# A change to a kernel

A Trainium2 kernel in raw Bass. Each change is traced through the code before it is run; then its result is given, and at the end why.

## The inputs

From the reference program:

~~~python
kernel_name = 'mk_rec_standalone_d1_rec_r8_1d18ba'
~~~

The reference program's inputs, by name, type and shape:

~~~text
r_X: int32 [2048, 39]
L0_rec_emb_table: float32 [39000, 64]
L0_rec_WQ: float32 [3, 64, 64]
L0_rec_WK: float32 [3, 64, 64]
L0_rec_WV: float32 [3, 64, 64]
L0_rec_WR: float32 [3, 64, 64]
L0_rec_W1: float32 [2496, 512]
L0_rec_b1: float32 [512]
L0_rec_W2: float32 [512, 256]
L0_rec_b2: float32 [256]
L0_rec_W3: float32 [256, 1]
L0_rec_b3: float32 [1]
L0_rec_Wlin: float32 [2496, 1]
~~~

## The kernel

This version passes the check below.

~~~python
import itertools
from contextlib import ExitStack
import concourse.bass as bass
from concourse import mybir
F32 = mybir.dt.float32
F32R = mybir.dt.float32r
I32 = mybir.dt.int32
ALU = mybir.AluOpType
ACTF = mybir.ActivationFunctionType
AX = mybir.AxisListType
def autoint(nc, X, table, WQ, WK, WV, WR, W1, b1, W2, b2, W3, b3, Wlin, out):
    BATCH, F = X.shape
    VOCAB = table.shape[0] // F
    D = table.shape[1]
    L = WQ.shape[0]
    H = 2
    DH = D // H
    N1, N2 = W1.shape[1], W2.shape[1]
    TB = 128
    TILES = BATCH // TB
    NP = TB // 2
    UP = 8
    C = UP * F
    UL = NP // UP
    NU = L * UL
    TOTAL = TILES * NU
    XC = NP * F
    FC = (F + 1) // 2
    LASTW = (F - 2 * (FC - 1)) * D
    BK = 4
    NB = FC // BK
    ER = 10
    HF = H * F
    FOLDS = (F - 1).bit_length()
    KR = 64 + F
    W = 512
    KC = N1 // 128
    EAT = W - TB
    G = UP
    SR = 256
    YR = HF + D
    VS = 3
    PS = 2
    XS = 5
    EXP_AT, PV_AT, NEW_AT = 1, 2, 3
    LEAD = 2
    STEPS = TOTAL + NEW_AT + 1
    H1T_AT = FC - 1
    L2_PARTS = [range(0, KC // 2)] + [range(c, c + 1) for c in range(KC // 2, KC)]
    L2_AT = H1T_AT + 1
    CONVERT_AHEAD = 2
    CR = 3
    WS = 4
    L2_LAST = L2_AT + len(L2_PARTS) - 1
    SUM_AT = 0
    W3_AT = 2
    NEXT = 17
    FIELDS_AT = [2, 2, 2, 2, 2, 2, 2, 2, 1, 2, 0, 2, 0, 2, 2, 0, 2, 2, 2, 0, 2, 2, 2, 2]
    FIRST_FIELDS_AT = [10] + 9 * [2] + [1, 2, 1, 2, 2, 1, 2]
    SHUFFLE_AT = {8: 0, 10: 1, 12: 2, 15: 3, 19: 4}
    LAG = NU - NEXT
    GATHERED = list(itertools.accumulate(FIELDS_AT[NEXT:] + FIELDS_AT[:NEXT]))
    FIRST_GATHERED = list(itertools.accumulate(FIRST_FIELDS_AT))
    def chunk_steps(gathered, first, start):
        steps = []
        for n in range(FC):
            ready = first + next(i for i, done in enumerate(gathered) if done >= min(2 * n + 2, F)) + 1
            steps.append(max(ready, steps[-1] + 1 if steps else start))
        return steps
    CHUNK_STEPS = chunk_steps(GATHERED, -LAG, -3)
    FIRST_CHUNK_STEPS = chunk_steps(FIRST_GATHERED, 0, 0)
    def chunk_at(s):
        if s in FIRST_CHUNK_STEPS:
            return 1, FIRST_CHUNK_STEPS.index(s)
        for t in (s // NU + 1, s // NU + 2):
            at = s - (t - 1) * NU
            if 1 < t < TILES and at in CHUNK_STEPS:
                return t, CHUNK_STEPS.index(at)
        return None
    def fields_at(s):
        if s < len(FIRST_GATHERED):
            return 1, range(FIRST_GATHERED[s] - FIRST_FIELDS_AT[s], FIRST_GATHERED[s])
        t, i = (s + LAG) // NU + 1, (s + LAG) % NU
        n = FIELDS_AT[s % NU]
        return (t, range(GATHERED[i] - n, GATHERED[i])) if 1 < t < TILES else (t, range(0))
    ctx = ExitStack()
    with ctx:
        def sb(name, shape, dt=F32):
            return ctx.enter_context(nc.sbuf_tensor(name, shape, dt))
        def bank(name):
            return ctx.enter_context(nc.psum_tensor(name, [128, W], F32))
        def sem(name):
            return ctx.enter_context(nc.semaphore(name))
        ident = sb("ident", [128, 128])
        ones_c = sb("ones_c", [128, 1])
        w_hi = sb("w_hi", [128, L, 3 * 128], F32R)
        w_lo = sb("w_lo", [128, L, 3 * 128], F32R)
        w1_hi = sb("w1_hi", [128, FC, N1], F32R)
        w1_lo = sb("w1_lo", [128, FC, N1], F32R)
        w2 = sb("w2", [128, KC, N2])
        b1_b = sb("b1_b", [128, N1])
        b2_b = sb("b2_b", [128, N2])
        w3_b = sb("w3_b", [128, N2])
        b3_b = sb("b3_b", [128, 1])
        wl_in = sb("wl_in", [F, 2, D])
        wl = sb("wl", [128, F])
        idx_in = sb("idx_in", [128, TILES, F], I32)
        f_off = sb("f_off", [128, F], I32)
        idx_t = sb("idx_t", [128, 2, F], I32)
        emb = sb("emb", [128, ER, 2 * D])
        embT = sb("embT", [128, 2, FC, TB])
        c_hi = sb("c_hi", [128, CR, TB], F32R)
        c_lo = sb("c_lo", [128, CR, TB], F32R)
        xs = sb("xs", [128, 2, XC])
        w1_in = xs[:, 1, 0:WS * N1].rearrange("q (s n) -> q s n", n=N1)
        x_hi = sb("x_hi", [128, XS, C], F32R)
        x_lo = sb("x_lo", [128, XS, C], F32R)
        w_all = embT[:, 1].rearrange("q c b -> q (c b)")[:, 0:L * (3 * 128 + D)].rearrange("q (l c) -> q l c", l=L)
        yv = sb("yv", [128, L, UP, YR])
        v_sb = sb("v_sb", [KR, VS, H, G, DH])
        v_x = sb("v_x", [KR, VS, G, DH])
        mx = sb("mx", [KR, G, H])
        sd = sb("sd", [KR, G, H, F])
        pe_sb = sd
        den = sb("den", [KR, G, H])
        rd = sb("rd", [KR, G, H])
        pn = sb("pn", [KR, PS, G, H, 64])
        pt = sb("pt", [KR, G, 2, F])
        red = sb("red", [128, TILES * NP])
        w_in = red[0:D, 0:2 * L * D].rearrange("q (k d) -> q k d", d=D)
        wT = red[0:D, 2 * L * D:4 * L * D].rearrange("q (k d) -> q k d", d=D)
        h1 = sb("h1", [128, N1])
        h1T = sb("h1T", [128, KC, 128])
        h2 = sb("h2", [128, N2])
        h2w = sb("h2w", [128, N2])
        dnn = sb("dnn", [128, TILES])
        att_o = sb("att_o", [128, TILES])
        dnn_o = sb("dnn_o", [128, TILES])
        tot = sb("tot", [128, TILES])
        y_out = sb("y_out", [TILES, 128])
        X0, X1, Ob, Mb = (bank(n) for n in ("X0", "X1", "Ob", "Mb"))
        XB = [X0, X1]
        SV = ctx.enter_context(nc.psum_tensor("SV", [128, 4 * W], F32))
        sv_regions = SV[0:KR, :].rearrange("q (g w) -> q g w", w=SR)
        sv_scores = sv_regions[:, :, 0:HF].rearrange("q g (h f) -> q g h f", f=F)
        sv_values = sv_regions[:, :, HF:HF + D].rearrange("q g (h c) -> q h g c", c=DH)
        ld_w = sem("ld_w")
        ld_i = sem("ld_i")
        ld_d = sem("ld_d")
        pre_pool = sem("pre_pool")
        pre_dve = sem("pre_dve")
        pre_pe = sem("pre_pe")
        weights_ready = sem("weights_ready")
        ld_w1 = [sem(f"ld_w1_{k}") for k in range(WS)]
        w1_hi_ready = sem("w1_hi_ready")
        w1_lo_ready = sem("w1_lo_ready")
        c_hi_ready = sem("c_hi_ready")
        c_lo_ready = sem("c_lo_ready")
        idx_ready = sem("idx_ready")
        idx_copied = sem("idx_copied")
        gathered = [sem(f"gathered{k}") for k in range(2 * ER)]
        first_tr_ps = sem("first_tr_ps")
        first_embT = sem("first_embT")
        tr_ps = sem("tr_ps")
        embT_ready = sem("embT_ready")
        shuffled = sem("shuffled")
        l1_ps = sem("l1_ps")
        h1_ready = sem("h1_ready")
        h1T_ps = sem("h1T_ps")
        h1T_ready = sem("h1T_ready")
        l2_ps = sem("l2_ps")
        h2_ready = sem("h2_ready")
        h2w_ready = sem("h2w_ready")
        lin_mult = sem("lin_mult")
        lin_sum = sem("lin_sum")
        dchain = sem("dchain")
        xh_ready = sem("xh_ready")
        xl_ready = sem("xl_ready")
        y_ps = sem("y_ps")
        y_ready = sem("y_ready")
        sv_ps = sem("sv_ps")
        v_ready = sem("v_ready")
        v_moved = [sem(f"v_moved{k}") for k in range(VS)]
        mx_ready = sem("mx_ready")
        sd_ready = sem("sd_ready")
        e_ready = sem("e_ready")
        den_ready = sem("den_ready")
        rd_ready = sem("rd_ready")
        pn_ready = sem("pn_ready")
        t_ps = sem("t_ps")
        pt_ready = sem("pt_ready")
        o_ps = sem("o_ps")
        x_new = sem("x_new")
        fin_pe = sem("fin_pe")
        fin_dve = sem("fin_dve")
        fin_act = sem("fin_act")
        stored = sem("stored")
        LD_W = 16 * (2 + 2 * L + 2 * L + 2)
        LD_D = 16 * 5
        block = ctx.enter_context(nc.Block())
        def regions(j):
            return slice(j * (G // 2), (j + 1) * (G // 2))
        def landed(eng, t, f):
            at = f % (2 * ER)
            eng.wait_ge(gathered[at], 16 * (t * len(range(at, F, 2 * ER)) + f // (2 * ER) + 1))
        def chunk_count(t, n):
            return (t - 1) * FC + n + 1
        def layer_of(u):
            return (u % NU) // UL
        def tile_step(s):
            return s // NU, s % NU
        def outputs(u):
            return u // NU * (NU - UL) + min(u % NU + 1, NU - UL)
        def last_outputs(u):
            return u // NU * UL + max(u % NU + 1 - (NU - UL), 0)
        def x_buffer(l):
            return min(l, 1)
        def weighted_outputs(u):
            return xs[:, 1, layer_cols(u)].rearrange("q (p f) -> q p f", f=F)
        def converted_at(s):
            t, n = tile_step(s + CONVERT_AHEAD + 1)
            return (t, n) if n < FC and t < TILES else None
        def chunk_embedded(eng, t, n):
            if t > 0:
                eng.wait_ge(embT_ready, chunk_count(t, n))
            else:
                eng.wait_ge(first_embT, n // BK + 1)
        def layer_cols(u):
            return slice((u % UL) * C, (u % UL + 1) * C)
        def x_pair(u, e, p):
            at = (u % UL) * C + p * F
            return xs[64 * e:64 * e + D, x_buffer(layer_of(u)), at:at + F]
        def at_least(eng, semaphore, value):
            if value > 0:
                eng.wait_ge(semaphore, value)
        @block.sync
        def _(sp):
            sp.dma_start(idx_in[:], X.rearrange("(t p) f -> p t f", p=TB)).then_inc(ld_i, 16)
            sp.dma_start(w_in[:, 0:L, :], WQ.rearrange("l d c -> d l c")).then_inc(ld_w, 16)
            sp.dma_start(w_in[:, L:2 * L, :], WK.rearrange("l d c -> d l c")).then_inc(ld_w, 16)
            sp.wait_ge(pre_pool, 1)
            for l in range(L):
                for e in range(2):
                    lo = 64 * e
                    sp.dma_start(w_all[lo:lo + D, l, 256 + lo:256 + lo + D], WR[l]).then_inc(ld_w, 16)
                    sp.dma_start(w_all[lo:lo + D, l, 384:384 + D], WV[l]).then_inc(ld_w, 16)
            for e in range(2):
                sp.dma_start(wl_in[:, e, :], Wlin.rearrange("(f d) o -> f (d o)", f=F)).then_inc(ld_w, 16)
            sp.dma_start(w2[:], W2.rearrange("(c p) n -> p c n", p=128)).then_inc(ld_d, 16)
            sp.dma_start(b1_b[:], b1[None, :].to_broadcast([128, N1])).then_inc(ld_d, 16)
            sp.dma_start(b2_b[:], b2[None, :].to_broadcast([128, N2])).then_inc(ld_d, 16)
            sp.dma_start(w3_b[:], W3.rearrange("n o -> o n").to_broadcast([128, N2])).then_inc(ld_d, 16)
            sp.dma_start(b3_b[:], b3[None, :].to_broadcast([128, 1])).then_inc(ld_d, 16)
            for n in range(FC):
                w = LASTW if n == FC - 1 else 128
                at_least(sp, w1_lo_ready, n - WS + 1)
                sp.dma_start(w1_in[0:w, n % WS, :], W1[n * 128:n * 128 + w, :]).then_inc(ld_w1[n % WS], 16)
            for u in range(TOTAL):
                sp.wait_ge(v_ready, u + 1)
                for b in range(2):
                    lo, hi = 64 * b, 64 * (1 - b)
                    sp.dma_start(v_x[hi:hi + F, u % VS, :, :], v_sb[lo:lo + F, u % VS, 1 - b, :, :]).then_inc(v_moved[u % VS], 16)
            sp.wait_ge(fin_act, 1)
            sp.dma_start(out.rearrange("(t p) o -> t (p o)", p=128), y_out[:]).then_inc(stored, 16)
            sp.wait_ge(stored, 16)
        def shuffle(eng, t, k, e, odd):
            n = BK - 1 if odd and k == NB - 1 else BK
            src = embT[64 * odd:64 * odd + D, t % 2, k * BK:k * BK + n, NP * e:NP * (e + 1)]
            dst = xs[64 * e:64 * e + D, 0, :].rearrange("q (p f) -> q f p", f=F)
            f0 = 2 * BK * k + odd
            return eng.tensor_copy(dst[:, f0:f0 + 2 * (n - 1) + 1:2, :], src)
        @block.gpsimd
        def _(pool):
            nc.gpsimd.memset(w_all, 0.0).then_inc(pre_pool, 1)
            nc.gpsimd.iota(f_off[:], pattern=[[VOCAB, F]], base=0, channel_multiplier=0).then_inc(pre_pool, 1)
            nc.gpsimd.memset(ident[:], 0.0).then_inc(pre_pool, 1)
            pool.wait_ge(pre_pool, 3)
            nc.gpsimd.affine_select(out=ident[:], in_=ident[:], compare_op=ALU.not_equal, fill=1.0, base=0,
                                    pattern=[[-1, 128]], channel_multiplier=1).then_inc(pre_pool, 1)
            nc.gpsimd.memset(pn[:], 0.0).then_inc(pre_pool, 1)
            def gather(t, f):
                n = f // 2
                if f == 0:
                    nc.gpsimd.tensor_copy(idx_t[:, t % 2, :], idx_in[:, t, :]).then_inc(idx_copied, 1)
                    pool.wait_ge(idx_copied, t + 1)
                before = t * FC + n - ER
                if f % 2 == 0 and 0 <= before < FC:
                    pool.wait_ge(first_tr_ps, before // BK + 1)
                elif f % 2 == 0 and before >= FC:
                    pool.wait_ge(tr_ps, before - FC + 1)
                nc.gpsimd.indirect_dma_start(
                    out=emb[:, n % ER, f % 2 * D:(f % 2 + 1) * D], out_offset=None, in_=table,
                    in_offset=bass.IndirectOffsetOnAxis(ap=idx_t[:, t % 2, f:f + 1], axis=0),
                ).then_inc(gathered[f % (2 * ER)], 16)
            def shuffle_for(t, k):
                pool.wait_ge(embT_ready, (t - 1) * FC + BK * (k + 1))
                pool.wait_ge(sv_ps, 2 * ((t - 1) * NU + UL))
                pool.wait_ge(xl_ready, (t - 1) * NU + UL)
                for e in range(2):
                    for odd in range(2):
                        pool.wait_ge(shuffled, t * NB * 4 + k * 4 + e * 2 + odd)
                        shuffle(nc.gpsimd, t, k, e, odd).then_inc(shuffled, 1)
                pool.wait_ge(shuffled, t * NB * 4 + k * 4 + 4)
            pool.wait_ge(idx_ready, 1)
            for f in range(F):
                gather(0, f)
            pool.wait_ge(first_tr_ps, NB)
            for s in range(TOTAL):
                t, ts = tile_step(s)
                at_least(pool, o_ps, s - PV_AT)
                for f in fields_at(s)[1]:
                    gather(fields_at(s)[0], f)
                shuffles = ts in SHUFFLE_AT and t + 1 < TILES
                if shuffles:
                    for back in range(min(4, s + 1)):
                        for f in fields_at(s - back)[1]:
                            landed(pool, fields_at(s - back)[0], f)
                    shuffle_for(t + 1, SHUFFLE_AT[ts])
        @block.tensor
        def _(pe):
            pe.wait_ge(pre_pool, 5)
            pe.wait_ge(ld_w, LD_W)
            for k in range(2 * L):
                nc.tensor.transpose(X0[0:D, k * D:(k + 1) * D], w_in[:, k, :], ident[0:D, 0:D])
            nc.tensor.transpose(X1[0:128, 0:F], wl_in[:].rearrange("f e d -> f (e d)"),
                                ident[0:F, 0:F]).then_inc(pre_pe, 1)
            pe.wait_ge(pre_dve, 1)
            for l in range(L):
                for h in range(H):
                    for e in range(2):
                        last = nc.tensor.matmul([Ob, Mb][h][64 * e:64 * e + D, l * D:(l + 1) * D],
                                                wT[DH * h:DH * (h + 1), L + l, :],
                                                wT[DH * h:DH * (h + 1), l, :], start=True, stop=True)
            last.then_inc(pre_pe, 1)
            pe.wait_ge(weights_ready, 1)
            pe.wait_ge(ld_d, LD_D)
            def first_embedding(k):
                at_least(pe, first_embT, k)
                for c in range(BK):
                    n = k * BK + c
                    w = LASTW if n == FC - 1 else 128
                    for f in range(2 * n, min(2 * n + 2, F)):
                        landed(pe, 0, f)
                    last = nc.tensor.transpose(Mb[0:w, c * 128:(c + 1) * 128], emb[:, n % ER, 0:w], ident[:])
                last.then_inc(first_tr_ps, 1)
            def embedding(t, n, alone):
                w = LASTW if n == FC - 1 else 128
                for f in range(2 * n, min(2 * n + 2, F)):
                    landed(pe, t, f)
                at_least(pe, embT_ready, chunk_count(t, n) - 1)
                nc.tensor.matmul(Ob[0:w, EAT:EAT + TB], emb[:, n % ER, 0:w], ident[:], start=alone, stop=True,
                                 is_transpose=True, skip_group_check=True).then_inc(tr_ps, 1)
            def first_layer(t, n):
                i = t * FC + n
                pe.wait_ge(c_lo_ready, i + 1)
                if n == 0:
                    at_least(pe, h2_ready, t)
                nc.tensor.matmul(Mb[:], c_lo[:, i % CR, :], w1_hi[:, n, :], start=(n == 0), stop=False)
                nc.tensor.matmul(Mb[:], c_hi[:, i % CR, :], w1_lo[:, n, :], start=False, stop=False)
                return nc.tensor.matmul(Mb[:], c_hi[:, i % CR, :], w1_hi[:, n, :], start=False, stop=(n == FC - 1))
            def dense(t, s):
                if s < FC - 1:
                    last = first_layer(t, s + 1)
                    if s == FC - 2:
                        last.then_inc(l1_ps, 1)
                elif s == H1T_AT:
                    pe.wait_ge(h1_ready, t + 1)
                    for c in range(KC):
                        last = nc.tensor.transpose(Mb[:, c * 128:(c + 1) * 128], h1[:, c * 128:(c + 1) * 128], ident[:])
                    last.then_inc(h1T_ps, 1)
                elif s <= L2_LAST:
                    pe.wait_ge(h1T_ready, t + 1)
                    for c in L2_PARTS[s - L2_AT]:
                        last = nc.tensor.matmul(Mb[:, 0:N2], h1T[:, c, :], w2[:, c, :], start=(c == 0), stop=(c == KC - 1))
                    if s == L2_LAST:
                        last.then_inc(l2_ps, 1)
                elif t + 1 < TILES:
                    first_layer(t + 1, 0)
            def product(out_ps, l, at, slot):
                nc.tensor.matmul(out_ps, w_hi[:, l, at:at + 128], x_lo[:, slot, :], start=True, stop=False)
                nc.tensor.matmul(out_ps, w_lo[:, l, at:at + 128], x_hi[:, slot, :], start=False, stop=False)
                return nc.tensor.matmul(out_ps, w_hi[:, l, at:at + 128], x_hi[:, slot, :], start=False, stop=True)
            def transposes(u, j):
                for g in range(G // 2):
                    last = nc.tensor.transpose(XB[j][0:KR, g * 128:g * 128 + KR],
                                               pn[:, u % PS, j * (G // 2) + g, :, :].rearrange("q h f -> q (h f)")[:, 0:KR],
                                               ident[0:KR, 0:KR])
                last.then_inc(t_ps, 1)
            def scores(u):
                l = layer_of(u)
                for j in range(2):
                    if j == 0:
                        at_least(pe, v_ready, u)
                    for pp in range(2):
                        for e, b in ((0, 0), (1, 1), (0, 1), (1, 0)):
                            p = 4 * j + 2 * pp + b
                            at = ((2 * j + e) * 2 + pp) * SR
                            last = nc.tensor.matmul(SV[64 * b:64 * b + F, at:at + YR], x_pair(u, e, p),
                                                    yv[64 * e:64 * e + D, l, p, :],
                                                    start=True, stop=True, skip_group_check=True)
                    last.then_inc(sv_ps, 1)
            def attended(u):
                pe.wait_ge(v_moved[u % VS], 32 * (u // VS + 1))
                for p in range(UP):
                    j, pp, b = p // 4, p % 4 // 2, p % 2
                    if p % 4 == 0:
                        pe.wait_ge(pt_ready, 2 * u + j + 1)
                    for e in range(2):
                        g = (2 * j + e) * 2 + pp
                        for h in range(H):
                            lo, po = 64 * h, 64 * e + DH * h
                            v = v_sb[lo:lo + F, u % VS, h, g, :] if b == h else v_x[lo:lo + F, u % VS, g, :]
                            last = nc.tensor.matmul(Ob[po:po + DH, p * F:(p + 1) * F], v, pt[lo:lo + F, g, b, :],
                                                    start=False, stop=True, skip_group_check=True)
                last.then_inc(o_ps, 1)
            for k in range(NB):
                first_embedding(k)
            pe.wait_ge(first_embT, NB)
            pe.wait_ge(w1_lo_ready, FC)
            first_layer(0, 0)
            for s in range(STEPS):
                t, ts = tile_step(s)
                u = s - PV_AT
                if s < TOTAL:
                    pe.wait_ge(xl_ready, s + 1)
                    for h in range(H):
                        at_least(pe, pt_ready, 2 * (u - 1) + h + 1)
                        product(XB[h][:, 0:C], layer_of(s), h * 128, s % XS).then_inc(y_ps, 1)
                    dense(t, ts)
                if 0 < u <= TOTAL:
                    if layer_of(u - 1) == L - 1:
                        pe.wait_ge(lin_mult, last_outputs(u - 1))
                    else:
                        pe.wait_ge(x_new, outputs(u - 1))
                if 0 <= u < TOTAL:
                    if chunk_at(s - 1):
                        pe.wait_ge(embT_ready, chunk_count(*chunk_at(s - 1)))
                    product(Ob[:, 0:C], layer_of(u), 256, u % XS)
                if chunk_at(s):
                    embedding(*chunk_at(s), u < 0)
                if 0 <= u < TOTAL:
                    pe.wait_ge(pn_ready, u + 1)
                    for j in range(2):
                        pe.wait_ge(y_ready, min(2 * s + j + 1, 2 * TOTAL))
                        transposes(u, j)
                if s < TOTAL:
                    pe.wait_ge(y_ready, 2 * s + 2)
                    scores(s)
                if 0 <= u < TOTAL:
                    attended(u)
            pe.wait_ge(lin_sum, TILES * UL)
            for t in range(TILES):
                for e in range(2):
                    lo = 64 * e
                    last = nc.tensor.matmul(X0[lo:lo + NP, t:t + 1], red[lo:lo + D, t * NP:(t + 1) * NP],
                                            ones_c[lo:lo + D, :], start=True, stop=True)
            last.then_inc(fin_pe, 1)
            pe.wait_ge(fin_dve, 2)
            nc.tensor.transpose(X1[0:TILES, 0:128], tot[:], ident[:]).then_inc(fin_pe, 1)
        @block.scalar
        def _(act):
            def first_embedding(k):
                act.wait_ge(first_tr_ps, k + 1)
                n = BK - 1 if k == NB - 1 else BK
                last = nc.scalar.copy(embT[:, 0, k * BK:k * BK + n, :].rearrange("q c b -> q (c b)"), Mb[:, 0:n * 128])
                if n < BK:
                    last = nc.scalar.copy(embT[0:LASTW, 0, k * BK + n, :], Mb[0:LASTW, n * 128:])
                last.then_inc(first_embT, 1)
            def evacuate_embedding(t, n):
                w = LASTW if n == FC - 1 else 128
                act.wait_ge(tr_ps, chunk_count(t, n))
                nc.scalar.copy(embT[0:w, t % 2, n, :], Ob[0:w, EAT:EAT + TB]).then_inc(embT_ready, 1)
            def split_high(u):
                if u % NU < UL:
                    act.wait_ge(shuffled, (u // NU + 1) * NB * 4)
                else:
                    act.wait_ge(x_new, outputs(u - UL))
                at_least(act, o_ps, u - XS + 1)
                nc.scalar.copy(x_hi[:, u % XS, :], xs[:, x_buffer(layer_of(u)), layer_cols(u)]).then_inc(xh_ready, 1)
            def convert_high(t, n):
                i = t * FC + n
                w = LASTW if n == FC - 1 else 128
                chunk_embedded(act, t, n)
                if i >= CR:
                    at_least(act, o_ps, (i - CR) // FC * NU + (i - CR) % FC - PV_AT)
                    act.wait_ge(c_lo_ready, i - CR + 1)
                nc.scalar.copy(c_hi[0:w, i % CR, :], embT[0:w, t % 2, n, :]).then_inc(c_hi_ready, 1)
            act.wait_ge(weights_ready, 1)
            for k in range(NB):
                for n in range(k * BK, (k + 1) * BK):
                    w = LASTW if n == FC - 1 else 128
                    act.wait_ge(ld_w1[n % WS], 16 * (n // WS + 1))
                    nc.scalar.copy(w1_hi[0:w, n, :], w1_in[0:w, n % WS, :]).then_inc(w1_hi_ready, 1)
                first_embedding(k)
                if k == 0:
                    for n in range(CONVERT_AHEAD + 1):
                        convert_high(0, n)
            for u in range(LEAD):
                split_high(u)
            for s in range(STEPS):
                t, ts = tile_step(s)
                u = s - NEW_AT
                if 0 <= u < TOTAL and layer_of(u) < L - 1:
                    act.wait_ge(o_ps, u + 1)
                    if layer_of(u) == 0:
                        at_least(act, lin_sum, (u // NU - 1) * UL + u % UL + 1)
                    nc.scalar.activation(xs[:, 1, layer_cols(u)], Ob[:, 0:C], ACTF.Relu).then_inc(x_new, 1)
                if chunk_at(s - 1):
                    at_least(act, o_ps, s - PV_AT)
                    evacuate_embedding(*chunk_at(s - 1))
                if s + LEAD < TOTAL:
                    split_high(s + LEAD)
                if s < TOTAL:
                    at_least(act, sv_ps, 2 * s)
                    for h in range(H):
                        act.wait_ge(y_ps, 2 * s + h + 1)
                        nc.scalar.copy(yv[:, layer_of(s), :, h * F:(h + 1) * F],
                                       XB[h][:, 0:C].rearrange("q (p f) -> q p f", f=F)).then_inc(y_ready, 1)
                u = s - EXP_AT
                if 0 <= u < TOTAL:
                    at_least(act, pn_ready, u)
                    act.wait_ge(sd_ready, 2 * u + 2)
                    nc.scalar.activation(pe_sb[:], sd[:], ACTF.Exp).then_inc(e_ready, 1)
                    at_least(act, o_ps, u - VS + 1)
                    nc.scalar.copy(v_sb[:, u % VS, :, :, :], sv_values).then_inc(v_ready, 1)
                if s < TOTAL and ts == H1T_AT:
                    act.wait_ge(h1T_ps, t + 1)
                    nc.scalar.activation(h1T[:].rearrange("q k b -> q (k b)"), Mb[:], ACTF.Relu).then_inc(h1T_ready, 1)
                u = s - PV_AT
                if 0 <= u < TOTAL:
                    at_least(act, o_ps, u)
                    for j in range(2):
                        act.wait_ge(t_ps, 2 * u + j + 1)
                        nc.scalar.copy(pt[:, j * (G // 2):(j + 1) * (G // 2), :, :].rearrange("q g b f -> q (g b) f"),
                                       XB[j][0:KR, :].rearrange("q (n f) -> q n f", f=64)[:, :, 0:F]).then_inc(pt_ready, 1)
                if converted_at(s):
                    convert_high(*converted_at(s))
            act.wait_ge(fin_pe, 2)
            nc.scalar.activation(y_out[:], X1[0:TILES, 0:128], ACTF.Sigmoid).then_inc(fin_act, 1)
        @block.vector
        def _(dve):
            nc.vector.memset(SV[:], 0.0)
            nc.vector.memset(ones_c[:], 1.0)
            nc.vector.memset(w1_hi[LASTW:, FC - 1, :].bitcast(F32), 0.0)
            nc.vector.memset(w1_lo[LASTW:, FC - 1, :].bitcast(F32), 0.0)
            dve.wait_ge(ld_i, 16)
            dve.wait_ge(pre_pool, 2)
            nc.vector.tensor_tensor(idx_in[:], idx_in[:],
                                    f_off[:, None, :].to_broadcast([128, TILES, F]), ALU.add).then_inc(idx_ready, 1)
            dve.wait_ge(pre_pe, 1)
            nc.vector.tensor_copy(wl[:], X1[:, 0:F])
            nc.vector.tensor_copy(red[0:D, 2 * L * D:4 * L * D], X0[0:D, 0:2 * L * D]).then_inc(pre_dve, 1)
            for l in range(L):
                nc.vector.tensor_copy(yv[:, l, :, HF:YR], w_all[:, l:l + 1, 384:384 + D].to_broadcast([128, UP, D]))
            dve.wait_ge(pre_pe, 2)
            for e in range(2):
                lo = 64 * e
                for h in range(H):
                    last = nc.vector.tensor_copy(
                        w_all[lo:lo + D, :, h * 128 + lo:h * 128 + lo + D],
                        [Ob, Mb][h][lo:lo + D, 0:L * D].rearrange("q (l d) -> q l d", l=L))
            last.then_inc(dchain, 1)
            dve.wait_ge(dchain, 1)
            nc.vector.tensor_copy(w_hi[:], w_all[:, :, 0:384]).then_inc(dchain, 1)
            dve.wait_ge(dchain, 2)
            nc.vector.tensor_tensor(w_lo[:], w_all[:, :, 0:384], w_hi[:], ALU.subtract).then_inc(weights_ready, 1)
            dve.wait_ge(ld_d, LD_D)
            def split_low(u):
                dve.wait_ge(xh_ready, u + 1)
                nc.vector.tensor_tensor(x_lo[:, u % XS, :], xs[:, x_buffer(layer_of(u)), layer_cols(u)], x_hi[:, u % XS, :],
                                        ALU.subtract).then_inc(xl_ready, 1)
            def convert_low(t, n):
                i = t * FC + n
                w = LASTW if n == FC - 1 else 128
                dve.wait_ge(c_hi_ready, i + 1)
                nc.vector.tensor_tensor(c_lo[0:w, i % CR, :], embT[0:w, t % 2, n, :], c_hi[0:w, i % CR, :],
                                        ALU.subtract).then_inc(c_lo_ready, 1)
            for k in range(NB):
                for n in range(k * BK, (k + 1) * BK):
                    w = LASTW if n == FC - 1 else 128
                    dve.wait_ge(w1_hi_ready, n + 1)
                    nc.vector.tensor_tensor(w1_lo[0:w, n, :], w1_in[0:w, n % WS, :], w1_hi[0:w, n, :],
                                            ALU.subtract).then_inc(w1_lo_ready, 1)
                dve.wait_ge(first_embT, k + 1)
                if k == 0:
                    for n in range(CONVERT_AHEAD + 1):
                        convert_low(0, n)
                for e in range(2):
                    for odd in range(2):
                        shuffle(nc.vector, 0, k, e, odd).then_inc(shuffled, 1)
            for u in range(LEAD):
                split_low(u)
            def weighted(u):
                dve.wait_ge(o_ps, u + 1)
                if chunk_at(u + PV_AT):
                    dve.wait_ge(embT_ready, chunk_count(*chunk_at(u + PV_AT)))
                nc.vector.scalar_tensor_tensor(out=weighted_outputs(u),
                                               in0=Ob[:, 0:C].rearrange("q (p f) -> q p f", f=F), scalar=0.0,
                                               in1=wl[:, None, :].to_broadcast([128, UP, F]),
                                               op0=ALU.max, op1=ALU.mult).then_inc(lin_mult, 1)
            def summed(u):
                dve.wait_ge(lin_mult, last_outputs(u))
                at = u // NU * NP + u % UL * UP
                nc.vector.tensor_reduce(red[:, at:at + UP], weighted_outputs(u),
                                        AX.X, ALU.add).then_inc(lin_sum, 1)
            def dense_output(t):
                dve.wait_ge(h2_ready, t + 1)
                nc.vector.scalar_tensor_tensor(out=h2w[:], in0=h2[:], scalar=0.0, in1=w3_b[:],
                                               op0=ALU.max, op1=ALU.mult).then_inc(h2w_ready, 1)
                dve.wait_ge(h2w_ready, t + 1)
                nc.vector.tensor_reduce(dnn[:, t:t + 1], h2w[:], AX.X, ALU.add)
            for s in range(TOTAL):
                t, ts = tile_step(s)
                for j in range(2):
                    dve.wait_ge(sv_ps, 2 * s + j + 1)
                    nc.vector.tensor_reduce(mx[:, regions(j), :], sv_scores[:, regions(j)], AX.X, ALU.max).then_inc(mx_ready, 1)
                at_least(dve, e_ready, s)
                for j in range(2):
                    gs = regions(j)
                    dve.wait_ge(mx_ready, 2 * s + j + 1)
                    nc.vector.tensor_tensor(sd[:, gs], sv_scores[:, gs],
                                            mx[:, gs, :, None].to_broadcast([KR, G // 2, H, F]),
                                            ALU.subtract).then_inc(sd_ready, 1)
                u = s - PV_AT
                if u >= 0 and layer_of(u) == L - 1:
                    weighted(u)
                if s + LEAD < TOTAL:
                    split_low(s + LEAD)
                if converted_at(s):
                    convert_low(*converted_at(s))
                if t > 0 and 0 <= ts - SUM_AT < UL:
                    summed(t * NU - UL + ts - SUM_AT)
                if u >= TOTAL - UL:
                    summed(u)
                dve.wait_ge(e_ready, s + 1)
                nc.vector.tensor_reduce(den[:], pe_sb[:], AX.X, ALU.add).then_inc(den_ready, 1)
                dve.wait_ge(den_ready, s + 1)
                nc.vector.reciprocal(rd[:], den[:]).then_inc(rd_ready, 1)
                dve.wait_ge(rd_ready, s + 1)
                at_least(dve, t_ps, 2 * (s - PS + 1))
                nc.vector.tensor_tensor(pn[:, s % PS, :, :, 0:F], pe_sb[:], rd[:, :, :, None].to_broadcast([KR, G, H, F]),
                                        ALU.mult).then_inc(pn_ready, 1)
                if ts == H1T_AT - 2:
                    dve.wait_ge(l1_ps, t + 1)
                    nc.vector.tensor_tensor(h1[:], Mb[:], b1_b[:], ALU.add).then_inc(h1_ready, 1)
                if ts == L2_LAST - 1:
                    dve.wait_ge(l2_ps, t + 1)
                    nc.vector.tensor_tensor(h2[:], Mb[:, 0:N2], b2_b[:], ALU.add).then_inc(h2_ready, 1)
                if ts == W3_AT and t > 0:
                    dense_output(t - 1)
            dense_output(TILES - 1)
            for u in range(TOTAL - PV_AT, TOTAL):
                weighted(u)
                summed(u)
            dve.wait_ge(fin_pe, 1)
            nc.vector.tensor_scalar(att_o[:], X0[:, 0:TILES], 0.0, None, ALU.max)
            nc.vector.tensor_scalar(dnn_o[:], dnn[:], b3_b[:, 0:1], 0.0, ALU.add, ALU.max).then_inc(fin_dve, 1)
            dve.wait_ge(fin_dve, 1)
            nc.vector.tensor_tensor(tot[:], att_o[:], dnn_o[:], ALU.add).then_inc(fin_dve, 1)
_INS = ["r_X", "L0_rec_emb_table", "L0_rec_WQ", "L0_rec_WK", "L0_rec_WV", "L0_rec_WR", "L0_rec_W1", "L0_rec_b1",
        "L0_rec_W2", "L0_rec_b2", "L0_rec_W3", "L0_rec_b3", "L0_rec_Wlin"]
def kernel(**inputs):
    import numpy as np
    import concourse.bacc as bacc
    from concourse.bass_utils import run_bass_kernel_spmd
    nc = bacc.Bacc("TRN2", target_bir_lowering=False, num_devices=1)
    arrays, args = {}, []
    for name in _INS:
        a = np.ascontiguousarray(inputs[name])
        arrays[name] = a
        args.append(nc.dram_tensor(name, a.shape, mybir.dt.from_np(a.dtype), kind="ExternalInput").ap())
    out = nc.dram_tensor("y", (inputs["r_X"].shape[0], 1), F32, kind="ExternalOutput").ap()
    autoint(nc, *args, out)
    r = run_bass_kernel_spmd(nc, [arrays], core_ids=[0])
    return r.results[0]["y"]
~~~

## The check

Each version is built for the chip and then run in the instruction-level simulator with its race detector on. The run must end, and the outputs must be finite and agree with the reference within bounds. A version can fail by a data race, a semaphore race, a deadlock, NaN or inf, wrong values, a read of memory that it has not written, or a refusal by the build. The simulator fills memory that was never written with NaN and refuses most reads of bytes that still belong to an earlier tile.

## Change 1, to the kernel above

~~~diff
--- before.py
+++ after.py
@@ -33,6 +33,7 @@
     HF = H * F
     FOLDS = (F - 1).bit_length()
     KR = 64 + F
+    KT = KR + KR % 2
     W = 512
     KC = N1 // 128
     EAT = W - TB
@@ -52,8 +53,9 @@
     CR = 3
     WS = 4
     L2_LAST = L2_AT + len(L2_PARTS) - 1
+    FLOAT32_AT = range(H1T_AT, L2_LAST + 1)
     SUM_AT = 0
-    W3_AT = 2
+    W3_AT = UL + 1
     NEXT = 17
     FIELDS_AT = [2, 2, 2, 2, 2, 2, 2, 2, 1, 2, 0, 2, 0, 2, 2, 0, 2, 2, 2, 0, 2, 2, 2, 2]
     FIRST_FIELDS_AT = [10] + 9 * [2] + [1, 2, 1, 2, 2, 1, 2]
@@ -124,7 +126,7 @@
         pe_sb = sd
         den = sb("den", [KR, G, H])
         rd = sb("rd", [KR, G, H])
-        pn = sb("pn", [KR, PS, G, H, 64])
+        pn = sb("pn", [KT, PS, G, H, 64])
         pt = sb("pt", [KR, G, 2, F])
         red = sb("red", [128, TILES * NP])
         w_in = red[0:D, 0:2 * L * D].rearrange("q (k d) -> q k d", d=D)
@@ -174,6 +176,7 @@
         lin_mult = sem("lin_mult")
         lin_sum = sem("lin_sum")
         dchain = sem("dchain")
+        sv_cleared = sem("sv_cleared")
         xh_ready = sem("xh_ready")
         xl_ready = sem("xl_ready")
         y_ps = sem("y_ps")
@@ -190,6 +193,7 @@
         t_ps = sem("t_ps")
         pt_ready = sem("pt_ready")
         o_ps = sem("o_ps")
+        o_half = sem("o_half")
         x_new = sem("x_new")
         fin_pe = sem("fin_pe")
         fin_dve = sem("fin_dve")
@@ -251,6 +255,7 @@
             sp.dma_start(b2_b[:], b2[None, :].to_broadcast([128, N2])).then_inc(ld_d, 16)
             sp.dma_start(w3_b[:], W3.rearrange("n o -> o n").to_broadcast([128, N2])).then_inc(ld_d, 16)
             sp.dma_start(b3_b[:], b3[None, :].to_broadcast([128, 1])).then_inc(ld_d, 16)
+            sp.wait_ge(weights_ready, 1)
             for n in range(FC):
                 w = LASTW if n == FC - 1 else 128
                 at_least(sp, w1_lo_ready, n - WS + 1)
@@ -307,7 +312,7 @@
             pool.wait_ge(first_tr_ps, NB)
             for s in range(TOTAL):
                 t, ts = tile_step(s)
-                at_least(pool, o_ps, s - PV_AT)
+                at_least(pool, o_half, s - PV_AT)
                 for f in fields_at(s)[1]:
                     gather(fields_at(s)[0], f)
                 shuffles = ts in SHUFFLE_AT and t + 1 < TILES
@@ -328,12 +333,10 @@
             for l in range(L):
                 for h in range(H):
                     for e in range(2):
-                        last = nc.tensor.matmul([Ob, Mb][h][64 * e:64 * e + D, l * D:(l + 1) * D],
+                        last = nc.tensor.matmul(SV[64 * e:64 * e + D, h * W + l * D:h * W + (l + 1) * D],
                                                 wT[DH * h:DH * (h + 1), L + l, :],
                                                 wT[DH * h:DH * (h + 1), l, :], start=True, stop=True)
             last.then_inc(pre_pe, 1)
-            pe.wait_ge(weights_ready, 1)
-            pe.wait_ge(ld_d, LD_D)
             def first_embedding(k):
                 at_least(pe, first_embT, k)
                 for c in range(BK):
@@ -382,9 +385,9 @@
                 return nc.tensor.matmul(out_ps, w_hi[:, l, at:at + 128], x_hi[:, slot, :], start=False, stop=True)
             def transposes(u, j):
                 for g in range(G // 2):
-                    last = nc.tensor.transpose(XB[j][0:KR, g * 128:g * 128 + KR],
-                                               pn[:, u % PS, j * (G // 2) + g, :, :].rearrange("q h f -> q (h f)")[:, 0:KR],
-                                               ident[0:KR, 0:KR])
+                    last = nc.tensor.transpose(XB[j][0:KT, g * 128:g * 128 + KT],
+                                               pn[:, u % PS, j * (G // 2) + g, :, :].rearrange("q h f -> q (h f)")[:, 0:KT],
+                                               ident[0:KT, 0:KT])
                 last.then_inc(t_ps, 1)
             def scores(u):
                 l = layer_of(u)
@@ -412,12 +415,17 @@
                             v = v_sb[lo:lo + F, u % VS, h, g, :] if b == h else v_x[lo:lo + F, u % VS, g, :]
                             last = nc.tensor.matmul(Ob[po:po + DH, p * F:(p + 1) * F], v, pt[lo:lo + F, g, b, :],
                                                     start=False, stop=True, skip_group_check=True)
+                    if p == UP // 2 - 1:
+                        last.then_inc(o_half, 1)
                 last.then_inc(o_ps, 1)
             for k in range(NB):
                 first_embedding(k)
             pe.wait_ge(first_embT, NB)
             pe.wait_ge(w1_lo_ready, FC)
             first_layer(0, 0)
+            pe.wait_ge(weights_ready, 1)
+            pe.wait_ge(sv_cleared, 1)
+            pe.wait_ge(ld_d, LD_D)
             for s in range(STEPS):
                 t, ts = tile_step(s)
                 u = s - PV_AT
@@ -426,16 +434,17 @@
                     for h in range(H):
                         at_least(pe, pt_ready, 2 * (u - 1) + h + 1)
                         product(XB[h][:, 0:C], layer_of(s), h * 128, s % XS).then_inc(y_ps, 1)
-                    dense(t, ts)
+                    if ts not in FLOAT32_AT:
+                        dense(t, ts)
                 if 0 < u <= TOTAL:
                     if layer_of(u - 1) == L - 1:
                         pe.wait_ge(lin_mult, last_outputs(u - 1))
                     else:
                         pe.wait_ge(x_new, outputs(u - 1))
                 if 0 <= u < TOTAL:
-                    if chunk_at(s - 1):
-                        pe.wait_ge(embT_ready, chunk_count(*chunk_at(s - 1)))
                     product(Ob[:, 0:C], layer_of(u), 256, u % XS)
+                if s < TOTAL and ts in FLOAT32_AT:
+                    dense(t, ts)
                 if chunk_at(s):
                     embedding(*chunk_at(s), u < 0)
                 if 0 <= u < TOTAL:
@@ -447,6 +456,8 @@
                     pe.wait_ge(y_ready, 2 * s + 2)
                     scores(s)
                 if 0 <= u < TOTAL:
+                    if chunk_at(s):
+                        pe.wait_ge(embT_ready, chunk_count(*chunk_at(s)))
                     attended(u)
             pe.wait_ge(lin_sum, TILES * UL)
             for t in range(TILES):
@@ -485,13 +496,12 @@
                     at_least(act, o_ps, (i - CR) // FC * NU + (i - CR) % FC - PV_AT)
                     act.wait_ge(c_lo_ready, i - CR + 1)
                 nc.scalar.copy(c_hi[0:w, i % CR, :], embT[0:w, t % 2, n, :]).then_inc(c_hi_ready, 1)
-            act.wait_ge(weights_ready, 1)
             for k in range(NB):
+                first_embedding(k)
                 for n in range(k * BK, (k + 1) * BK):
                     w = LASTW if n == FC - 1 else 128
                     act.wait_ge(ld_w1[n % WS], 16 * (n // WS + 1))
                     nc.scalar.copy(w1_hi[0:w, n, :], w1_in[0:w, n % WS, :]).then_inc(w1_hi_ready, 1)
-                first_embedding(k)
                 if k == 0:
                     for n in range(CONVERT_AHEAD + 1):
                         convert_high(0, n)
@@ -505,9 +515,6 @@
                     if layer_of(u) == 0:
                         at_least(act, lin_sum, (u // NU - 1) * UL + u % UL + 1)
                     nc.scalar.activation(xs[:, 1, layer_cols(u)], Ob[:, 0:C], ACTF.Relu).then_inc(x_new, 1)
-                if chunk_at(s - 1):
-                    at_least(act, o_ps, s - PV_AT)
-                    evacuate_embedding(*chunk_at(s - 1))
                 if s + LEAD < TOTAL:
                     split_high(s + LEAD)
                 if s < TOTAL:
@@ -526,6 +533,8 @@
                 if s < TOTAL and ts == H1T_AT:
                     act.wait_ge(h1T_ps, t + 1)
                     nc.scalar.activation(h1T[:].rearrange("q k b -> q (k b)"), Mb[:], ACTF.Relu).then_inc(h1T_ready, 1)
+                if chunk_at(s):
+                    evacuate_embedding(*chunk_at(s))
                 u = s - PV_AT
                 if 0 <= u < TOTAL:
                     at_least(act, o_ps, u)
@@ -539,7 +548,6 @@
             nc.scalar.activation(y_out[:], X1[0:TILES, 0:128], ACTF.Sigmoid).then_inc(fin_act, 1)
         @block.vector
         def _(dve):
-            nc.vector.memset(SV[:], 0.0)
             nc.vector.memset(ones_c[:], 1.0)
             nc.vector.memset(w1_hi[LASTW:, FC - 1, :].bitcast(F32), 0.0)
             nc.vector.memset(w1_lo[LASTW:, FC - 1, :].bitcast(F32), 0.0)
@@ -558,9 +566,10 @@
                 for h in range(H):
                     last = nc.vector.tensor_copy(
                         w_all[lo:lo + D, :, h * 128 + lo:h * 128 + lo + D],
-                        [Ob, Mb][h][lo:lo + D, 0:L * D].rearrange("q (l d) -> q l d", l=L))
+                        SV[lo:lo + D, h * W:h * W + L * D].rearrange("q (l d) -> q l d", l=L))
             last.then_inc(dchain, 1)
             dve.wait_ge(dchain, 1)
+            nc.vector.memset(SV[:], 0.0).then_inc(sv_cleared, 1)
             nc.vector.tensor_copy(w_hi[:], w_all[:, :, 0:384]).then_inc(dchain, 1)
             dve.wait_ge(dchain, 2)
             nc.vector.tensor_tensor(w_lo[:], w_all[:, :, 0:384], w_hi[:], ALU.subtract).then_inc(weights_ready, 1)
@@ -614,6 +623,9 @@
                 for j in range(2):
                     dve.wait_ge(sv_ps, 2 * s + j + 1)
                     nc.vector.tensor_reduce(mx[:, regions(j), :], sv_scores[:, regions(j)], AX.X, ALU.max).then_inc(mx_ready, 1)
+                u = s - PV_AT
+                if u >= 0 and layer_of(u) == L - 1:
+                    weighted(u)
                 at_least(dve, e_ready, s)
                 for j in range(2):
                     gs = regions(j)
@@ -621,9 +633,6 @@
                     nc.vector.tensor_tensor(sd[:, gs], sv_scores[:, gs],
                                             mx[:, gs, :, None].to_broadcast([KR, G // 2, H, F]),
                                             ALU.subtract).then_inc(sd_ready, 1)
-                u = s - PV_AT
-                if u >= 0 and layer_of(u) == L - 1:
-                    weighted(u)
                 if s + LEAD < TOTAL:
                     split_low(s + LEAD)
                 if converted_at(s):
@@ -638,7 +647,7 @@
                 nc.vector.reciprocal(rd[:], den[:]).then_inc(rd_ready, 1)
                 dve.wait_ge(rd_ready, s + 1)
                 at_least(dve, t_ps, 2 * (s - PS + 1))
-                nc.vector.tensor_tensor(pn[:, s % PS, :, :, 0:F], pe_sb[:], rd[:, :, :, None].to_broadcast([KR, G, H, F]),
+                nc.vector.tensor_tensor(pn[0:KR, s % PS, :, :, 0:F], pe_sb[:], rd[:, :, :, None].to_broadcast([KR, G, H, F]),
                                         ALU.mult).then_inc(pn_ready, 1)
                 if ts == H1T_AT - 2:
                     dve.wait_ge(l1_ps, t + 1)
~~~

### Trace

1. Hunks in order.
   - Adds `KT`, `FLOAT32_AT`, and `W3_AT = UL + 1`; `pn` gets `KT` partitions.
   - New semaphores `sv_cleared` and `o_half`.
   - SP waits `weights_ready` before the W1 loads; Pool throttles on `o_half` instead of `o_ps`.
   - Weight-product matmuls move from `Ob`/`Mb` to `SV` banks 0 and 1; PE start waits move below `first_layer(0, 0)`.
   - `transposes` use `KT`; `attended` increments `o_half` at p == 3.
   - `dense` at `FLOAT32_AT` moves after the `Ob` product.
   - PE's `embT_ready` wait moves from before the next step's product to before the same step's `attended`.
   - ScalarE drops its `weights_ready` wait, runs `first_embedding(k)` earlier, and moves the evacuation from step s+1 to step s, without its `o_ps` wait.
   - VectorE moves the `SV` memset after the weight copies, moves `weighted` before `sd`, and writes `pn[0:KR]`.

2. Constants. `FIELDS_AT` has 24 entries summing to 39, so F = 39, NU = 24, FC = 20, NB = 5. The 128-wide chunk gives D = 64, so L = 3, UL = 8, C = 312, KR = 103, KT = 104. `L2_PARTS` has three entries for KC = 4, so H1T_AT = 19, L2_LAST = 22, FLOAT32_AT = 19..22, W3_AT = 9.

3. Does the 104th row or column of `pn` hold unwritten bytes? `nc.gpsimd.memset(pn[:], 0.0)` covers all 104 partitions and each 64-wide half. VectorE writes only 103 rows and 39 columns per half, so row 103 and column 64+39 = 103 stay zero. PE waits `pre_pool` 5. The output `XB[j][0:104, ...]` stays inside one bank. Closed.

4. `SV` at start-up. PE writes columns h*512 + l*64 up to 192, each group start and stop, with `pre_pe` 2 on the last. VectorE copies them out, waits `dchain` 1, then clears `SV` and raises `sv_cleared`. PE waits `sv_cleared` before the first `scores`. VectorE's `tensor_copy(w_hi)` needs only `dchain` 1. Unwritten rows 39..63 are zeroed before `mx`. Closed.

5. Start order. `first_embedding(0)` on PE now writes `Mb` before `weights_ready`, and `Mb` no longer carries weight products. ScalarE writes `embT[:, 0]`, while `w_all` lies in `embT[:, 1]`; the first evacuation into slot 1 follows a PE embedding, which is after `weights_ready`. `X0`/`X1` are overwritten only after that wait. SP's new wait needs `ld_w`, whose DMAs are already issued, and nothing from W1. ScalarE block k does `first_embedding(k)` and then the W1 copies, while VectorE block k waits `w1_hi_ready` and then `first_embT`; no cycle appears.

6. Pool on `o_half`. At step s the value s-2 comes from PE step s-1, as before but earlier. Are emb slots still protected? `gather` waits `first_tr_ps` or `tr_ps`, which follow PE's `landed`, so a second increment of a `gathered` semaphore comes after its previous wait. Shuffle k=3 of tile 1 at step 15 waits chunk 15, embedded at step 16; its fields 30, 31 were gathered by step 11. No block.

7. Dense at 19..22. VectorE's `h2` at ts = 21 waits `l2_ps` from PE step 22, whose dense is now behind `lin_mult` for output 19. That increment comes from `weighted(19)` in VectorE iteration 21, ahead of the `h2` wait. ScalarE's step 19 waits `h1T_ps`; PE step 19 needs output 16's `lin_mult`, from VectorE iteration 18. It ends.

8. `weighted` before `sd`. At iteration s it waits `o_ps` s-1, from PE step s's `attended(s-2)`. That needs `pn_ready` s-1 (iteration s-2), `pt_ready` from ScalarE step s (whose exp needs `sd` of iteration s-1), and ScalarE's evacuation of step s. None needs `sd` of iteration s. No deadlock.

9. The `Ob` bank with the moved evacuation. ScalarE reads `Ob[0:w, 384:512]`, PE's product writes `Ob[:, 0:312]`: disjoint bytes, one bank, common quadrants. The Trainium skill's PSUM page says that two engines in one bank and quadrant collide even at different addresses, and that ordering must be by bank. A middle step, s = 10: product, embedding, `tr_ps`, evacuation, then PE waits `embT_ready` before `attended`, so step 11's product is ordered behind the read. `weighted` waits `chunk_at(u + PV_AT)`, which is the same step's chunk. Good there.

10. The first steps. `FIRST_GATHERED` begins 10, so chunk 0 has ready = 0 + 0 + 1 = 1: `FIRST_CHUNK_STEPS` starts 1, 2, 3. At s = 1, u = -1: `embedding(1, 0, True)` writes `Ob`. The new wait sits under `if 0 <= u < TOTAL:`, so step 1 never waits for its evacuation. At s = 2, u = 0, PE issues `product(Ob[:, 0:C], ...)`. The removed lines waited `embT_ready` for `chunk_at(1)` precisely here.

11. Does another wait order ScalarE's step-1 evacuation before that product?
    - `xl_ready` 3 comes from VectorE iteration 0, behind ScalarE step 0.
    - `pt_ready` is asked for 2*(0-1)+h+1 <= 0, so no wait is emitted.
    - `dense(0, 2)` asks `c_lo_ready` 4, converted in step 0.
    - `0 < u` is false, so neither `lin_mult` nor `x_new` is waited for.
    - PE's `scores(1)` waits `y_ready` 4 and `v_ready` 1; both are raised in ScalarE step 1 before `evacuate_embedding`.
    - `embedding(1, 1)` waits `embT_ready` 1, but after the product.

    So no chain orders them. On time alone, the evacuation follows the `v_sb` copy directly while PE runs sixteen `scores` matmuls and two products, so an actual overlap is unlikely; the missing edge remains.

12. Does the last step have the same gap? `chunk_at` yields only t < TILES, so no chunk falls where u >= TOTAL. The gap is met once, at steps 1 and 2.

13. Weighing. Start-up, slots, semaphores and the moved dense parts close. The single open place is ScalarE's read of `Ob` at step 1 against PE's `Ob` product at step 2, in one bank with no ordering wait. Values would probably be right, since bytes are disjoint and timing separates the two; a detector that goes by ordering and bank would report a race. The forecast is a data race, with doubt over whether byte-disjoint accesses are flagged.

Verdict before the run: it fails with a data race (chance of passing: 38 in 100).

### Result

The version failed with a data race.

~~~text
PsumBankConflict: PSUM bank conflict (core 0): PE WRITE(Ob) and the earlier Activation READ(Ob) both use PSUM bank 2, partitions 0-31, and nothing orders them: the earlier instruction is Activation instruction #41 and engine PE is only synchronized with Activation instructions through #40.
Prior Instruction I-37908 : ACT TensorCopy wait:S[tr_ps]>=1 out=[dt.float32@embT_set+2560:[[5120, 128], [1, 128]]] in=[dt.float32@Ob_set+384:[[512, 128], [1, 128]]]  update:S[embT_ready]++1
Current Instruction I-5334 :  PE Matmult out=[dt.float32@Ob_set:[[512, 128], [1, 312]]] in=[dt.float32r@x_lo_set:[[1560, 128], [1, 312]], dt.float32r@w_hi_set+256:[[1152, 128], [1, 128]]] start_tensor_calc=True stop_tensor_calc=False tile_size=(128, 128) tile_position=(0, 0) 
~~~

## Why change 1 failed

Another version passed the same check. Against the failing version:

~~~diff
--- before.py
+++ after.py
@@ -455,9 +455,9 @@
                 if s < TOTAL:
                     pe.wait_ge(y_ready, 2 * s + 2)
                     scores(s)
+                if chunk_at(s):
+                    pe.wait_ge(embT_ready, chunk_count(*chunk_at(s)))
                 if 0 <= u < TOTAL:
-                    if chunk_at(s):
-                        pe.wait_ge(embT_ready, chunk_count(*chunk_at(s)))
                     attended(u)
             pe.wait_ge(lin_sum, TILES * UL)
             for t in range(TILES):
~~~

At step s = 1, u = s - PV_AT = -1. `FIRST_CHUNK_STEPS` begins at 1, so PE transposes chunk 0 of tile 1 into `Ob[0:w, EAT:EAT + TB]`, and ScalarE reads those columns, 384 to 511, in `evacuate_embedding` (I-37908, embT offset 2560 = 20·128). Change 1 puts PE's `embT_ready` wait under `if 0 <= u < TOTAL:`, so step 1 skips it. At step 2, u = 0, PE issues `product(Ob[:, 0:C], ...)` (I-5334) into columns 0 to 311 of the same bank. PE's other waits reach only ScalarE work ahead of the evacuation; the message's #40 is likely the `v_sb` copy that raises `v_ready`.

In the passing kernel `if chunk_at(s - 1): pe.wait_ge(embT_ready, ...)` stood directly before that product.

The repair lifts the wait out of the `u` test, so step 1 waits for `embT_ready` 1. That adds the missing order and is a cure.

The deciding rule is in the message: one bank, one quadrant, nothing orders them. The Trainium skill's PSUM page agrees that disjoint columns collide when accesses overlap in time. Whether these two would overlap on a chip is not run; `scores(1)` and other matmuls stand between, so harm there is unclear.

The trace in hindsight. The forecast was right, and by the right cause. Step 10 decided it, with step 11 ruling out every other wait.

Step 6 is false in "its fields 30, 31 were gathered by step 11": `FIRST_GATHERED` is 31 at index 11 and 32 at index 12, so field 31 is gathered at step 12. This still precedes the shuffle at step 15.

The result settles the doubt of step 13: accesses by two engines to disjoint bytes in one bank and quadrant are flagged when unordered. The timing guess of step 11, that overlap is "unlikely", stays not run; its list of PE work also leaves out the three `dense(0, 2)` matmuls. The trace named no second fault.

To carry over. When a wait guarding a PSUM bank moves to another pipeline stage, check that the new enclosing condition holds on every step where the guarded access happens, the fill steps with u < 0 first. Order accesses by bank and quadrant even where their columns are disjoint.
